# A change to a kernel

A Trainium2 kernel in Tile for eight cores. Each change is traced through the code before it is run; then its result is given, and at the end why.

## The inputs

From the reference program:

~~~python
kernel_name = 'mk_xattn_ffn_d1_seqx_r2_6a3d5d'
~~~

The reference program's inputs, by name, type and shape, before any split over the cores:

~~~text
x: bfloat16 [2, 2048, 512]
ctx_1024: bfloat16 [2, 128, 512]
L0_xattn_Wq: bfloat16 [512, 512]
L0_xattn_Wk: bfloat16 [512, 512]
L0_xattn_Wv: bfloat16 [512, 512]
L0_xattn_Wo: bfloat16 [512, 512]
L0_xattn_gq: bfloat16 [32]
L0_xattn_bq: bfloat16 [32]
L0_xattn_gk: bfloat16 [32]
L0_xattn_bk: bfloat16 [32]
L0_ffn_Win: bfloat16 [512, 64]
L0_ffn_bin_: bfloat16 [64]
L0_ffn_W1: bfloat16 [64, 16]
L0_ffn_b1: bfloat16 [64, 16]
L0_ffn_W2: bfloat16 [64, 16]
L0_ffn_b2: bfloat16 [64]
L0_ffn_Wout: bfloat16 [64, 512]
L0_ffn_bout: bfloat16 [512]
~~~

## The kernel

This version passes the check below.

~~~python
import concourse.bass as bass
import concourse.tile as tile
from concourse import mybir
from concourse.libnrt import PhysicalAddress
from concourse.replica_groups import get_dma_mask_from_physical, logical_to_physical_core_id
BF = mybir.dt.bfloat16
F32 = mybir.dt.float32
ACT = mybir.ActivationFunctionType
ALU = mybir.AluOpType
AX = mybir.AxisListType
ENG = mybir.EngineType
D = 512
H = 16
HD = 32
KV = 128
M = 64
NT = 4
EPS = 1e-5
SCALE = 1.0 / float(HD) ** 0.5
BOUND = 30.0
ORDER = (
    "n10 cT consts na0 n11 cTe rl0 rx0 k ke na1 rl1 kc n30 ksq xT0 rx1 n12 n31 kv na2 n13 xT1 xTe0 gp kln kex "
    "xTe1 kn na3 kb q0 rl2 qh0 rx2 gpp fpp qe0 g4 nm2 n32 fpe gc q1 tm fpw gb vv tme fl vve qe1 c0 cs sq0 cse "
    "c1 xT2 sq1 v0 ln0 xTe2 ex0 kt kte v1 q2 cb vb qn0 ln1 ec qe2 n33 xT3 s0b s0a flp xTe3 sd ex1 e0b wt c2 "
    "sa0 flx q3 sq2 v2 wte qn1 sae0 vx av0b e0a qe3 r0b s1b s1a o0b ww sa2 ln2 av0a sa1 wwe sae2 sa3 c3 r0a "
    "e1b wwb sae1 av1b ex2 sae3 qn2 o0a sq3 wi0 e1a oT0 v3 r1b o1b ln3 ex3 oTe0 wi1 fpc s2b s2a e2a av1a sg0 "
    "qn3 r1a sc0 o1a e2b wo0 oT1 av2a fpool s3b s3a bn0 ba0 rsl0 oTe1 r2a x2e0 av2b rsx0 r2b sb0 wo1 sg1 o2a "
    "e3a st0 o2b bn1 oT2 e3b ste0 sc1 av3b h0 wi2 ba1 r3b oTe2 av3a wo2 hh0 x2e1 rsl1 r3a rsx1 g0 sb1 o3b o3a "
    "st1 oT3 gT0 fi0a f0a ste1 bn2 oTe3 ba2 fi0b h1 f0b y0a y0b rsl2 wi3 sg2 hh1 sc2 rsx2 wo3 sb2 x2e2 g1 st2 "
    "bn3 ste2 gT1 ba3 fi1a f1a rsl3 fi1b f1b h2 sg3 y1a y1b rsx3 sc3 fi2a sb3 st3 hh2 x2e3 ste3 g2 gT2 fi2b h3 "
    "fi3b f2a y2a f2b hh3 fi3a y2b g3 gT3 f3a f3b y3a y3b"
).split()
GROUPS = {"near": (1, 2, 3), "far": (4, 5, 6, 7)}
PIECES = [n for n in ORDER if n[0] == "y"]
ON_ACT = frozenset((
    "cTe ke xTe0 xTe1 qe0 qe1 ste0 oTe2 x2e1 sb1 gT0 ste1 oTe3 y0a y0b x2e2 gT1 y1a y1b sb3 ste3 gT2 y2a y2b "
    "gT3 y3b"
).split())
ON_POOL = frozenset((
    "n32 n33 qn1 qn2 qn3"
).split())
ON_F32 = frozenset((
    "xTe2 xTe3 oTe0"
).split())
HALVED = ""
POST = "oT oTe wi wo bn x2e ba rsl rsx sg sc sb st ste h hh g gT fi f y".split()
HEAT = {"": 9, "cT": 5, "k": 4}
def swapped(r):
    return (r & 1) | ((r & 2) << 1) | ((r & 4) >> 1)
def input_shard_spec():
    return {
        "x": ("core_b", ("core_a", "hbm"), None),
        "ctx_1024": ("core_b", None, None),
        "L0_xattn_Wk": (None, ("core_a", "hbm")),
        "L0_xattn_Wv": (None, ("core_a", "hbm")),
    }
def kernel(tc, ins, outs):
    nc = tc.nc
    out = outs[0]
    x = ins["x"]
    ctx = ins["ctx_1024"]
    xt_view = x[:, :, :].rearrange("b (p t) d -> p (b t) d", t=NT)
    out_view = out[:, :, :].rearrange("b (r p t) d -> p (b r) t d", t=NT, p=128)
    from contextlib import ExitStack
    with ExitStack() as es:
        const = es.enter_context(tc.tile_pool(name="const", bufs=1))
        work = es.enter_context(tc.tile_pool(name="work", bufs=NT))
        ps_s = es.enter_context(tc.tile_pool(name="ps_s", bufs=2, space=bass.MemoryType.PSUM))
        ps = es.enter_context(tc.tile_pool(name="ps", bufs=4, space=bass.MemoryType.PSUM))
        recvs = [const.tile([128, 8, NT, D], BF, name=f"recv{i}") for i in range(2)]
        ysends = [const.tile([128, NT, D], BF, name=f"ysend{i}") for i in range(2)]
        knall = const.tile([128, 8, 128], BF, name="knall")
        vall = const.tile([128, 8, 128], BF, name="vall")
        wwall = const.tile([128, 8, M], BF, name="wwall")
        cc = es.enter_context(tc.collective(replica_groups=[list(range(8))],
                                         shared_outs=[r[:] for r in recvs] + [knall[:], vall[:], wwall[:]],
                                         sems=2 * len(PIECES) + 4))
        nc.scalar.preload_act_table_set("natural_log_exp_and_others")
        x_sb = const.tile([128, NT, D], BF, name="x_sb")
        c_sb = const.tile([128, D], BF, name="c_sb")
        wk = const.tile([128, 4, 128], BF, name="wk")
        wq = const.tile([128, 4, D], BF, name="wq")
        wv = const.tile([128, 4, 128], BF, name="wv")
        wo = const.tile([128, 4, D], BF, name="wo")
        win = const.tile([128, 4, M], BF, name="win")
        wout = const.tile([M + 1, D], BF, name="wout")
        gv = const.tile([HD, 3], BF, name="gv")
        fp = const.tile([M, 50], BF, name="fp")
        def wview(n):
            return ins[n][:, :].rearrange("(k p) n -> p k n", p=128)
        nc.sync.dma_start(c_sb[:], ctx[0, :, :])
        nc.sync.dma_start(x_sb[:, 0], xt_view[:, 0])
        nc.sync.dma_start(wk[:], ins["L0_xattn_Wk"][:, :].rearrange("(p k) n -> p k n", k=4))
        nc.sync.dma_start(x_sb[:, 1], xt_view[:, 1])
        nc.sync.dma_start(x_sb[:, 2], xt_view[:, 2])
        for h in range(2):
            nc.sync.dma_start(wq[:, :, h * 256:(h + 1) * 256], wview("L0_xattn_Wq")[:, :, h * 256:(h + 1) * 256])
        nc.sync.dma_start(x_sb[:, 3], xt_view[:, 3])
        for i, n in enumerate(("gq", "gk", "bq")):
            nc.sync.dma_start(gv[:, i:i + 1], ins["L0_xattn_" + n][:].unsqueeze(1))
        nc.sync.dma_start(wv[:], ins["L0_xattn_Wv"][:, :].rearrange("(p k) n -> p k n", k=4))
        ident = const.tile([128, 128], BF, name="ident")
        blk = const.tile([128, 4, HD], BF, name="blk")
        dup = const.tile([M, 2, M], BF, name="dup")
        eye2 = const.tile([128, M], BF, name="eye2")
        mean = const.tile([128, 128], BF, name="mean")
        epst = const.tile([128, 1], F32, name="epst")
        gT4 = const.tile([M + 1, NT, 128], BF, name="gT4")
        zeros = const.tile([128, 128], BF, name="zeros")
        nc.vector.memset(zeros[:], 0.0)
        nc.vector.memset(epst[:], EPS)
        nc.vector.memset(blk[:], 1.0 / HD)
        nc.vector.memset(mean[:], 1.0 / D)
        nc.vector.memset(gT4[M:M + 1, :, :], 1.0)
        with tc.manual_schedule(engines={ENG.Pool}):
            nc.gpsimd.memset(ident[:], 1.0)
            nc.gpsimd.affine_select(out=ident[:], in_=ident[:], pattern=[[-1, 128]], compare_op=ALU.is_equal,
                                    fill=0.0, base=0, channel_multiplier=1)
            nc.gpsimd.affine_select(out=blk[:], in_=blk[:], pattern=[[-HD, 4], [0, HD]], compare_op=ALU.is_ge,
                                    fill=0.0, base=0, channel_multiplier=1)
            nc.gpsimd.affine_select(out=blk[:], in_=blk[:], pattern=[[HD, 4], [0, HD]], compare_op=ALU.is_ge,
                                    fill=0.0, base=HD - 1, channel_multiplier=-1)
            nc.gpsimd.dma_start(fp[:, 0:16], ins["L0_ffn_W1"][:, :])
            nc.gpsimd.dma_start(fp[:, 16:32], ins["L0_ffn_b1"][:, :])
            nc.gpsimd.dma_start(fp[:, 32:48], ins["L0_ffn_W2"][:, :])
            nc.gpsimd.dma_start(fp[:, 48:49], ins["L0_ffn_bin_"][:].unsqueeze(1))
            nc.gpsimd.dma_start(fp[:, 49:50], ins["L0_ffn_b2"][:].unsqueeze(1))
            nc.gpsimd.tensor_copy(dup[:], ident[0:M, 0:M].unsqueeze(1).to_broadcast([M, 2, M]))
            nc.gpsimd.tensor_tensor(eye2[:], ident[:, 0:M], ident[:, M:2 * M], ALU.add)
        blk2 = blk[:].rearrange("p a b -> p (a b)")
        cen = const.tile([128, 128], BF, name="cen")
        one = const.tile([HD, 1], BF, name="one")
        nc.vector.memset(one[:], 1.0)
        warm = ps_s.tile([128, 2, 4, 128], F32, name="warm", tag="s")
        def heat(n):
            for _ in range(n):
                nc.tensor.matmul(warm[:, 0, 0, :], zeros[:], zeros[:],
                                 start=True, stop=True)
        rep = const.tile([HD, 4, HD], BF, name="rep")
        gp = const.tile([HD, 2], BF, name="gp")
        gsq = const.tile([HD, 2], F32, name="gsq")
        gfl = const.tile([HD, 2], BF, name="gfl")
        flag = const.tile([1, 1], mybir.dt.int32, name="flag")
        g4 = const.tile([128, 2], F32, name="g4")
        gc = const.tile([128, 128], BF, name="gc")
        tmat = const.tile([128, 128], BF, name="tmat")
        gbsel = const.tile([128, 4], BF, name="gbsel")
        cT = const.tile([128, 4, 128], BF, name="cT")
        kT = const.tile([128, 128], BF, name="kT")
        kn = const.tile([128, 128], BF, name="kn")
        vloc = const.tile([128, 128], BF, name="vloc")
        kt = const.tile([128, 4, 128], BF, name="kt")
        ec = const.tile([128, H], F32, name="ec")
        vx = const.tile([128, H, HD + 1], BF, name="vx")
        pf = const.tile([128, 25], F32, name="pf")
        bb = const.tile([128, 8], F32, name="bb")
        w1e = const.tile([128, 8, 128], BF, name="w1e")
        nb1e = const.tile([128, 8, 128], BF, name="nb1e")
        w2sel = const.tile([128, 8, 128], BF, name="w2sel")
        nc.vector.memset(w2sel[:], 0.0)
        wb = const.tile([M, 16], F32, name="wb")
        gcon = const.tile([M, 1], F32, name="gcon")
        winc = const.tile([128, 4, M], BF, name="winc")
        mv1 = const.tile([128, NT, 2], F32, name="mv1")
        rs1 = const.tile([128, NT, 1], F32, name="rs1")
        nm1 = const.tile([128, NT, 1], F32, name="nm1")
        sd1 = const.tile([128, NT, 1], F32, name="sd1")
        wchT = const.tile([128, 4, 128], BF, name="wchT")
        wwl = const.tile([128, M], BF, name="wwl")
        out_set = [0]
        P = {}
        S = {}
        def psum(n, shape, dt=F32):
            P[n] = ps.tile(shape, dt, name="p_" + n, tag="m")
            return P[n]
        def sbuf(n, t, shape, dt=BF):
            S[n + t] = work.tile(shape, dt, name=n)
            return S[n + t]
        def evac(n, dst, src):
            if n in ON_ACT:
                nc.scalar.copy(dst, src)
            else:
                nc.vector.tensor_copy(dst, src)
        def transposes(n, en, src, ks):
            mm = en in ON_ACT or en in ON_F32
            p = psum(n, [128, len(ks), 128], F32 if mm else BF)
            for z, k in enumerate(ks):
                blk_k = src[:, k, :] if n == "cT" else src[:, k * 128:(k + 1) * 128]
                if mm:
                    nc.tensor.matmul(p[:, z, :], blk_k, ident[:], start=True, stop=True)
                else:
                    nc.tensor.transpose(p[:, z, :], blk_k, ident[:])
        def proj_T(n, w, rhsT, dts):
            if n not in P:
                psum(n, [128, 4, 128])
            for dt in dts:
                for k in range(4):
                    nc.tensor.matmul(P[n][:, dt, :], w[:, k, dt * 128:(dt + 1) * 128], rhsT[:, k, :],
                                     start=(k == 0), stop=(k == 3))
        def rsqrt_eps(dst, tmp, var):
            nc.scalar.activation(tmp, var, ACT.Ln, bias=epst[0:var.shape[0], 0:1])
            nc.scalar.activation(dst, tmp, ACT.Exp, scale=-0.5)
        def consts():
            nc.vector.tensor_tensor(cen[:], ident[:], blk2, ALU.subtract)
            nc.vector.tensor_copy(rep[:], ident[0:HD, 0:HD].unsqueeze(1).to_broadcast([HD, 4, HD]))
        def gp_():
            nc.vector.tensor_tensor(gp[:, 0:1], gv[:, 0:1], gv[:, 1:2], ALU.mult)
            nc.vector.tensor_tensor(gp[:, 1:2], gv[:, 2:3], gv[:, 1:2], ALU.mult)
        def fl():
            nc.gpsimd.tensor_tensor(gsq[:], gp[:], gp[:], ALU.mult)
            nc.gpsimd.tensor_scalar(gfl[:], gsq[:], BOUND * BOUND / HD, None, ALU.is_gt)
        def flp():
            p = psum("flp", [1, 1])
            for z in range(2):
                nc.tensor.matmul(p[:], one[:], gfl[:, z:z + 1], start=(z == 0), stop=(z == 1))
        def flx():
            nc.vector.tensor_copy(flag[:], P["flp"][:])
        def gpp():
            nc.tensor.matmul(psum("gpp", [128, 2])[:], rep[:].rearrange("p a b -> p (a b)"), gp[:],
                             start=True, stop=True)
        def g4_():
            nc.vector.tensor_copy(g4[:], P["gpp"][:])
        def gc_():
            nc.vector.tensor_scalar(gc[:], cen[:], g4[:, 0:1], None, ALU.mult)
        def gb_():
            nc.vector.tensor_scalar(gbsel[:], blk[:, :, 0], g4[:, 1:2], float(HD), ALU.mult, ALU.mult)
        def tm():
            nc.tensor.matmul(psum("tm", [128, 128])[:], cen[:], gc[:], start=True, stop=True)
        def tme():
            nc.vector.tensor_copy(tmat[:], P["tm"][:])
        def cT_():
            transposes("cT", "cTe", c_sb[:].rearrange("s (p k) -> s k p", k=4), range(4))
        def cTe():
            evac("cTe", cT[:], P["cT"][:])
        def k_():
            p = psum("k", [128, 128])
            for k in range(4):
                nc.tensor.matmul(p[:], wk[:, k, :], cT[:, k, :], start=(k == 0), stop=(k == 3))
        def ke():
            evac("ke", kT[:], P["k"][:])
        def kc():
            nc.tensor.matmul(psum("kc", [128, 128])[:], cen[:], kT[:], start=True, stop=True)
        def ksq():
            nc.scalar.activation(sbuf("sq", "k", [128, 128])[:], P["kc"][:], ACT.Square)
        def kv():
            nc.tensor.matmul(psum("kv", [128, 128])[:], blk2, S["sqk"][:], start=True, stop=True)
        def kln():
            nc.scalar.activation(sbuf("lnv", "k", [128, 128], F32)[:], P["kv"][:], ACT.Ln, bias=epst[:, 0:1])
        def kex():
            nc.scalar.activation(sbuf("rr", "k", [128, 128])[:], S["lnvk"][:], ACT.Exp, scale=-0.5)
        def kn_():
            nc.vector.tensor_tensor(kn[:], P["kc"][:], S["rrk"][:], ALU.mult)
        def share(dst, src, sem):
            inc = cc.remote_dma_broadcast_einops(dst[:], src[:], remote_sem=sem, repeat="R p f -> S p R f")
            cc.wait_inc(sem, inc, acquire=[dst[:]])
        def kb():
            share(knall, kn, cc.sems[2 * len(PIECES) + 1])
            nc.gpsimd.memset(wo[0:1, 0, 0:1], 0.0)
            nc.sync.dma_start(wo[:], wview("L0_xattn_Wo"))
            nc.sync.dma_start(win[:], wview("L0_ffn_Win"))
            nc.sync.dma_start(wout[0:M, :], ins["L0_ffn_Wout"][:, :])
            nc.sync.dma_start(wout[M:M + 1, :], ins["L0_ffn_bout"][:].unsqueeze(0))
        def vb():
            share(vall, vloc, cc.sems[2 * len(PIECES) + 2])
        def kt_():
            nc.tensor.matmul(psum("kt", [128, 2, 2, 128])[:], tmat[:],
                             knall[:].rearrange("p (a r) k -> p a r k", a=2)[:, :, bass.ds(b_pe * 2, 2), :],
                             start=True, stop=True)
        def kte():
            evac("kte", kt[:].rearrange("p (a r) k -> p a r k", a=2), P["kt"][:])
        def cb():
            p = psum("cb", [128, H])
            for dt in range(4):
                nc.tensor.matmul(p[:, dt * 4:dt * 4 + 4], knall[:, bass.ds(b_pe * 2 + dt // 2 * 4 + dt % 2, 1), :].squeeze(1), gbsel[:],
                                 start=True, stop=True)
        def ec_():
            nc.scalar.activation(ec[:], P["cb"][:], ACT.Exp, scale=SCALE)
        def vv():
            p = psum("vv", [128, 128])
            for k in range(4):
                nc.tensor.matmul(p[:], cT[:, k, :], wv[:, k, :], start=(k == 0), stop=(k == 3))
        def vve():
            evac("vve", vloc[:], P["vv"][:])
        def vbatch():
            v_ = vall[:].rearrange("p (a r) (h d) -> p a (r h) d", a=2, d=HD)[:, :, bass.ds(b_dve * 8, 8), :]
            return vx[:].rearrange("p (a j) d -> p a j d", a=2)[:, :, :, 0:HD], v_
        def vx_():
            dst, v_ = vbatch()
            nc.vector.tensor_tensor(dst, v_, ec[:].rearrange("p (a j) -> p a j", a=2).unsqueeze(3).to_broadcast([128, 2, 8, HD]),
                                    ALU.mult)
            nc.vector.tensor_copy(vx[:, :, HD:HD + 1], ec[:].unsqueeze(2))
        def fpp():
            nc.tensor.matmul(psum("fpp", [128, 50])[:], dup[:].rearrange("p a b -> p (a b)"), fp[:],
                             start=True, stop=True)
        def fpe():
            p = P["fpp"]
            nc.vector.tensor_copy(pf[:, 24:25], p[:, 48:49])
            for jj in range(2):
                sl = slice(jj * M, (jj + 1) * M)
                nc.vector.tensor_copy(pf[sl, 0:24].rearrange("p (i j) -> p i j", i=3),
                                      p[sl, 0:48].rearrange("p (i j) -> p i j", i=3)[:, :, jj * 8:jj * 8 + 8])
        def fpw():
            nc.vector.scalar_tensor_tensor(bb[:], pf[:, 0:8], pf[:, 24:25], pf[:, 8:16], ALU.mult, ALU.add)
        def fpc():
            nc.vector.scalar_tensor_tensor(wb[:], fp[:, 0:16], pf[0:M, 24:25], fp[:, 16:32], ALU.mult, ALU.add)
            nc.vector.tensor_tensor(wb[:], wb[:], fp[:, 32:48], ALU.mult)
            nc.vector.tensor_reduce(gcon[:], wb[:], AX.X, ALU.add)
            nc.vector.tensor_tensor(gcon[:], gcon[:], fp[:, 49:50], ALU.add)
        def fpool():
            nc.gpsimd.tensor_copy(w1e[:], pf[:, 0:8].unsqueeze(2).to_broadcast([128, 8, 128]))
            nc.gpsimd.tensor_scalar(nb1e[:], bb[:].unsqueeze(2).to_broadcast([128, 8, 128]), -1.0, 0.0,
                                    ALU.mult, ALU.add)
            nc.gpsimd.tensor_tensor(w2sel[:, :, 0:M], eye2[:].unsqueeze(1).to_broadcast([128, 8, M]),
                                    pf[:, 16:24].unsqueeze(2).to_broadcast([128, 8, M]), ALU.mult)
        def cs_():
            p = psum("cs", [128, M])
            for k in range(4):
                nc.tensor.matmul(p[:], mean[:], win[:, k, :], start=(k == 0), stop=(k == 3))
        def cse():
            nc.vector.tensor_tensor(winc[:], win[:], P["cs"][:].unsqueeze(1).to_broadcast([128, 4, M]), ALU.subtract)
        def wt():
            transposes("wt", "wte", wo[:, bass.ds(pid_pe % 4, 1), :].squeeze(1), range(4))
        def wte():
            evac("wte", wchT[:], P["wt"][:])
        def ww():
            p = psum("ww", [128, M])
            for k in range(4):
                nc.tensor.matmul(p[:], wchT[:, k, :], winc[:, k, :], start=(k == 0), stop=(k == 3))
        def wwe():
            evac("wwe", wwl[:], P["ww"][:])
        def wwb():
            share(wwall, wwl, cc.sems[2 * len(PIECES) + 3])
        def sd():
            nc.gpsimd.tensor_scalar(sd1[:], mv1[:, :, 1:2], EPS, 0.0, ALU.add, ALU.add)
            nc.gpsimd.tensor_tensor(sd1[:], sd1[:], rs1[:], ALU.mult)
        def n1(t, i):
            nc.vector.bn_stats(sbuf("l1st", t, [128, 6], F32)[:], x_sb[:, i, :])
        def na(t, i):
            nc.vector.bn_aggr(mv1[:, i, :], S["l1st" + t][:])
        def rl(t, i):
            j = slice(i, NT if i == 2 else i + 1)
            nc.scalar.activation(rs1[:, j, :], mv1[:, j, 1:2], ACT.Ln, bias=epst[:, 0:1])
        def rx(t, i):
            j = slice(i, NT if i == 2 else i + 1)
            nc.scalar.activation(rs1[:, j, :], rs1[:, j, :], ACT.Exp, scale=-0.5)
        def nm(t, i):
            nc.gpsimd.tensor_tensor(nm1[:, 2:NT, :], mv1[:, 2:NT, 0:1], rs1[:, 2:NT, :], ALU.mult)
            nc.gpsimd.tensor_scalar(nm1[:, 2:NT, :], nm1[:, 2:NT, :], -1.0, 0.0, ALU.mult, ALU.add)
        def n3(t, i):
            xh = sbuf("xh", t, [128, D])
            if "n3" + t in ON_POOL:
                nc.gpsimd.tensor_scalar(xh[:], x_sb[:, i, :], rs1[:, i, :], nm1[:, i, :], ALU.mult, ALU.add)
            else:
                nc.vector.tensor_scalar(xh[:], x_sb[:, i, :], mv1[:, i, 0:1], rs1[:, i, :], ALU.subtract, ALU.mult)
        def xT(t, i):
            transposes("xT" + t, "xTe" + t, S["xh" + t], range(4))
        def xTe(t, i):
            evac("xTe" + t, sbuf("xT", t, [128, 4, 128])[:], P["xT" + t][:])
        def q(t, i):
            proj_T("q" + t, wq, S["xT" + t], range(2 if t == "0" else 4))
        def qh(t, i):
            proj_T("q" + t, wq, S["xT" + t], range(2, 4))
        def qe(t, i):
            evac("qe" + t, sbuf("qT", t, [128, 4, 128])[:], P["q" + t][:])
        def c(t, i):
            nc.tensor.matmul(psum("c" + t, [128, 4, 128])[:], cen[:], S["qT" + t][:], start=True, stop=True)
        def sq(t, i):
            nc.scalar.activation(sbuf("sq", t, [128, 4, 128])[:], P["c" + t][:], ACT.Square)
        def v(t, i):
            nc.tensor.matmul(psum("v" + t, [128, 4, 128])[:], blk2, S["sq" + t][:], start=True, stop=True)
        def ln(t, i):
            nc.scalar.activation(sbuf("lnv", t, [128, 4, 128], F32)[:], P["v" + t][:], ACT.Ln, bias=epst[:, 0:1])
        def ex(t, i):
            nc.scalar.activation(sbuf("rr", t, [128, 4, 128])[:], S["lnv" + t][:], ACT.Exp, scale=-0.5)
        def qn(t, i):
            e_ = nc.gpsimd if "qn" + t in ON_POOL else nc.vector
            e_.tensor_tensor(sbuf("qn", t, [128, 4, 128])[:], S["qT" + t][:], S["rr" + t][:], ALU.mult)
        def s(t, i, h):
            if h == "b":
                return
            ps4 = [ps_s.tile([128, 2, 4, 128], F32, name="p_s", tag="s") for _ in "ab"]
            P["s" + t + "a"], P["s" + t + "b"] = ps4
            for dt in range(4):
                for r in range(4):
                    nc.tensor.matmul(ps4[r // 2][:, r % 2, dt, :], kt[r * HD:(r + 1) * HD, dt, :],
                                     S["qn" + t][r * HD:(r + 1) * HD, dt, :], start=True, stop=True)
        def e(t, i, h):
            nc.scalar.activation(sbuf("pr" + h, t, [128, 2, 4, 128])[:], P["s" + t + h][:], ACT.Exp, scale=SCALE)
        def av(t, i, h):
            p = psum("av" + t + h, [128, 2, 4, HD + 1])
            for rr in range(2):
                r = "ab".index(h) * 2 + rr
                for dt in range(4):
                    nc.tensor.matmul(p[:, rr, dt, :], S["pr" + h + t][:, rr, dt, :], vx[:, dt * 4 + r, :],
                                     start=True, stop=True)
        def r(t, i, h):
            nc.vector.reciprocal(sbuf("rd" + h, t, [128, 2, 4, 1], F32)[:], P["av" + t + h][:, :, :, HD:HD + 1])
        def o(t, i, h):
            if "o" + t not in S:
                sbuf("o", t, [128, H, HD])
            ov = S["o" + t][:].rearrange("p (a r) d -> p r a d", r=4)
            r0 = "ab".index(h) * 2
            nc.vector.tensor_tensor(ov[:, r0:r0 + 2], P["av" + t + h][:, :, :, 0:HD],
                                    S["rd" + h + t][:].to_broadcast([128, 2, 4, HD]), ALU.mult)
        def half(h, n):
            return range(n) if h is None else range("ab".index(h) * n // 2, ("ab".index(h) + 1) * n // 2)
        def halved(t):
            return t in HALVED and not out_set[0]
        def cols(h):
            return slice(half(h, D)[0], half(h, D)[-1] + 1)
        def oT(t, i, h=None):
            n = t + (h or "")
            transposes("oT" + n, "oTe" + n, S["o" + t][:].rearrange("p h d -> p (h d)"), half(h, 4))
        def oTe(t, i, h=None):
            n = t + (h or "")
            evac("oTe" + n, sbuf("oT", n, [128, len(half(h, 4)), 128])[:], P["oT" + n][:])
        def wi(t, i, h=None):
            p = psum("wo" + t + (h or ""), [128, len(half(h, D))])
            nc.tensor.matmul(p[:], ident[:], x_sb[:, i, cols(h)], start=True, stop=False)
        def wo_(t, i, h=None):
            for k in range(4):
                oTk = S["oT" + t][:, k, :] if h is None else S["oT" + t + "ab"[k // 2]][:, k % 2, :]
                nc.tensor.matmul(P["wo" + t + (h or "")][:], oTk, wo[:, k, cols(h)], start=False, stop=(k == 3))
        def x2e(t, i, h=None):
            if "x2" + t not in S:
                sbuf("x2", t, [128, D])
            evac("x2e" + t + (h or ""), S["x2" + t][:, cols(h)], P["wo" + t + (h or "")][:])
        def bn(t, i, h=None):
            if "l2st" + t not in S:
                sbuf("l2st", t, [128, 2, 6], F32)
            nc.vector.bn_stats(S["l2st" + t][:, 1 if h == "b" else 0, :], P["wo" + t + (h or "")][:])
        def ba(t, i):
            st_ = S["l2st" + t][:, 0:2 if halved(t) else 1, :]
            nc.vector.bn_aggr(sbuf("mv", t, [128, 2], F32)[:], st_)
        def rsl(t, i):
            nc.scalar.activation(sbuf("rs", t, [128, 1], F32)[:], S["mv" + t][:, 1:2], ACT.Ln, bias=epst[:, 0:1])
        def rsx(t, i):
            nc.scalar.activation(S["rs" + t][:], S["rs" + t][:], ACT.Exp, scale=-0.5)
        def sa(t, i):
            p = psum("sa" + t, [128, M])
            for k in range(4):
                nc.tensor.matmul(p[:], S["xT" + t][:, k, :], winc[:, k, :], start=(k == 0), stop=(k == 3))
        def sae(t, i):
            nc.vector.tensor_scalar(sbuf("sae", t, [128, M], F32)[:], P["sa" + t][:], sd1[:, i, :], None, ALU.mult)
        def sg(t, i):
            p = psum("sg" + t, [128, M])
            for k in range(4):
                nc.tensor.matmul(p[:], S["oT" + t][:, k, :], wwall[:, k, :], start=(k == 0), stop=(k == 3))
        def sc(t, i):
            nc.vector.tensor_tensor(sbuf("sc", t, [128, M])[:], P["sg" + t][:], S["sae" + t][:], ALU.add)
        def sb(t, i):
            d = sbuf("sd", t, [128, 2, M])
            src = S["sc" + t][:].unsqueeze(1).to_broadcast([128, 2, M])
            if "sb" + t in ON_ACT:
                nc.scalar.activation(d[:], src, ACT.Copy, scale=S["rs" + t][:, 0:1])
            else:
                nc.vector.tensor_scalar(d[:], src, S["rs" + t][:, 0:1], None, ALU.mult)
        def st(t, i):
            nc.tensor.matmul(psum("st" + t, [128, 128])[:], S["sd" + t][:].rearrange("p a m -> p (a m)"),
                             ident[:], start=True, stop=True)
        def ste(t, i):
            evac("ste" + t, sbuf("sT", t, [128, 128])[:], P["st" + t][:])
        def h_(t, i, h=None):
            n = len(half(h, 8))
            j = slice(half(h, 8)[0], half(h, 8)[-1] + 1)
            nc.vector.tensor_tensor(sbuf("h", t + (h or ""), [128, n, 128])[:],
                                    S["sT" + t][:].unsqueeze(1).to_broadcast([128, n, 128]), w1e[:, j, :], ALU.mult)
        def hh(t, i, h=None):
            n = t + (h or "")
            j = slice(half(h, 8)[0], half(h, 8)[-1] + 1)
            nc.vector.tensor_tensor(S["h" + n][:], S["h" + n][:], nb1e[:, j, :], ALU.max)
        def g(t, i, h=None):
            if "g" + t not in P:
                psum("g" + t, [128, 128])
            for z, j in enumerate(half(h, 8)):
                nc.tensor.matmul(P["g" + t][:], w2sel[:, j, :], S["h" + t + (h or "")][:, z, :],
                                 start=(j == 0), stop=(j == 7))
        def gT_(t, i):
            if "gT" + t in ON_ACT:
                nc.scalar.activation(gT4[0:M, i, :], P["g" + t][0:M, :], ACT.Identity, bias=gcon[:, 0:1])
            else:
                nc.vector.tensor_scalar(gT4[0:M, i, :], P["g" + t][0:M, :], gcon[:, 0:1], None, ALU.add)
        def fi(t, i, h=None):
            p = psum("f" + t + (h or ""), [128, len(half(h, D))])
            nc.tensor.matmul(p[:], ident[:], S["x2" + t][:, cols(h)], start=True, stop=False)
        def f(t, i, h=None):
            nc.tensor.matmul(P["f" + t + (h or "")][:], gT4[:, i, :], wout[:, cols(h)], start=False, stop=True)
        def y(t, i, h=None):
            evac("y" + t + (h or ""), ysends[out_set[0]][:, i, cols(h)], P["f" + t + (h or "")][:])
        steps = dict(consts=consts, gp=gp_, fl=fl, flp=flp, flx=flx, gpp=gpp, g4=g4_, gc=gc_, gb=gb_, tm=tm, tme=tme, cT=cT_, cTe=cTe, k=k_,
                     ke=ke, kc=kc, ksq=ksq, kv=kv, kln=kln, kex=kex, kn=kn_, kb=kb, vb=vb, vve=vve, kt=kt_, kte=kte, cb=cb, ec=ec_, vv=vv,
                     vx=vx_, fpp=fpp, fpe=fpe, fpw=fpw, fpc=fpc, fpool=fpool, cs=cs_, cse=cse, wt=wt, wte=wte, ww=ww, wwe=wwe, wwb=wwb, sd=sd)
        tile_steps = dict(n1=n1, na=na, rl=rl, rx=rx, nm=nm, n3=n3, xT=xT, xTe=xTe, q=q, qh=qh, qe=qe, c=c, sq=sq, v=v, ln=ln,
                          ex=ex, qn=qn, s=s, e=e, av=av, r=r, o=o, oT=oT, oTe=oTe, wi=wi, wo=wo_, x2e=x2e, bn=bn,
                          ba=ba, rsl=rsl, rsx=rsx, sa=sa, sae=sae, sc=sc, sg=sg, sb=sb, st=st, ste=ste, h=h_, hh=hh, g=g,
                          gT=gT_, fi=fi, f=f, y=y)
        with tc.manual_schedule(engines={ENG.PE, ENG.Activation, ENG.DVE, ENG.Pool}):
            pid_pe = nc.tensor.partition_id()
            b_pe = (pid_pe // 2) % 2
            b_dve = (nc.vector.partition_id() // 2) % 2
            heat(HEAT[""])
            for name in ORDER:
                if name in steps:
                    steps[name]()
                elif name[-1] in "ab":
                    tile_steps[name[:-2]](name[-2], int(name[-2]), name[-1])
                else:
                    tile_steps[name[:-1]](name[-1], int(name[-1]))
                heat(HEAT.get(name, 0))
        def exchange(z0, pieces):
            recv, ysend = recvs[z0], ysends[z0]
            for arm in tc.SwitchCoreId([ENG.Pool, ENG.SP], n=256):
                lr = arm.logical % 8
                blk_ = swapped(lr)
                base = (arm.logical - lr) % 128
                def phys(rank):
                    return logical_to_physical_core_id(base + rank, arm.pa.node_id)
                def mask(rank):
                    return get_dma_mask_from_physical(phys(rank), phys(0))
                if lr == 0 and z0 == 0:
                    cc.wait_entry_barrier(synchronizes=[])
                def incs(g):
                    return sum(bin(mask(swapped(o))).count("1") for o in GROUPS[g])
                def send(t, h, sem):
                    pa = PhysicalAddress.from_phys(phys(0), node_id=arm.pa.node_id)
                    cc.remote_dma(recv[:, blk_, t, cols(h)], ysend[:, t, cols(h)], remote_sem=cc.sems[sem],
                                  pid=pa.pnc, routing_id=pa.rid, dma_engine_mask=mask(lr))
                if z0:
                    sem = 2 * len(PIECES)
                    if lr != 0:
                        send(slice(0, NT), None, sem)
                        continue
                    cc.wait_inc(cc.sems[sem], sum(incs(g) for g in GROUPS), acquire=[recv[:, 1:8]])
                    nc.sync.dma_start(out_view[:, 0], ysend[:])
                    nc.sync.dma_start(out_view[:, 1:8].rearrange("p r t d -> p r (t d)"),
                                      recv[:, 1:8].rearrange("p r t d -> p r (t d)"))
                    continue
                j = 0
                for t, parts in pieces:
                    if lr == 0:
                        nc.sync.dma_start(out_view[:, 0, t], ysend[:, t])
                        for k, (h, g) in enumerate((h, g) for h in parts for g in GROUPS):
                            rows = slice(GROUPS[g][0], GROUPS[g][-1] + 1)
                            cc.wait_inc(cc.sems[j + k], incs(g), acquire=[recv[:, rows, t, cols(h)]])
                            nc.sync.dma_start(out_view[:, rows, t, cols(h)], recv[:, rows, t, cols(h)])
                    else:
                        for k, h in enumerate(parts):
                            send(t, h, j + 2 * k + (blk_ in GROUPS["far"]))
                    j += 2 * len(parts)
        parts_of = {}
        for n in PIECES:
            parts_of.setdefault(int(n[1]), []).append(n[2:] or None)
        exchange(0, list(parts_of.items()))
        unsafe = nc.values_load(flag[0:1, 0:1], min_val=0, max_val=2 * HD)
        with tc.If(unsafe > 0):
            out_set[0] = 1
            gbB = const.tile([128, 128], BF, name="gbB")
            nc.vector.tensor_copy(gbB[:], g4[:, 1:2].to_broadcast([128, 128]))
            kng = const.tile([128, 4, 128], BF, name="kng")
            nc.vector.tensor_copy(kng[:].rearrange("p (a r) k -> p a r k", a=2),
                                  knall[:].rearrange("p (a r) k -> p a r k", a=2)[:, :, bass.ds(b_dve * 2, 2), :])
            nc.vector.tensor_copy(*vbatch())
            for i in range(NT):
                t = str(i)
                sbuf("o", t, [128, H, HD])
                ov = S["o" + t][:].rearrange("p (a r) d -> p r a d", r=4)
                for r_ in range(4):
                    sm = psum("sm", [128, 4, 128])
                    rows = slice(r_ * HD, (r_ + 1) * HD)
                    for dt in range(4):
                        nc.tensor.matmul(sm[:, dt, :], S["qn" + t][rows, dt, :], kt[rows, dt, :], start=True, stop=False)
                        nc.tensor.matmul(sm[:, dt, :], gbB[rows, :], kng[rows, dt, :], start=False, stop=True)
                    mx = work.tile([128, 4, 1], F32, name="mx")
                    nc.vector.tensor_reduce(mx[:, :, 0], sm[:], AX.X, ALU.max)
                    sd_ = work.tile([128, 4, 128], F32, name="sd_")
                    nc.vector.tensor_tensor(sd_[:], sm[:], mx[:].to_broadcast([128, 4, 128]), ALU.subtract)
                    pm = work.tile([128, 4, 128], BF, name="pm")
                    nc.scalar.activation(pm[:], sd_[:], ACT.Exp, scale=SCALE)
                    den = work.tile([128, 4, 1], F32, name="den")
                    nc.vector.tensor_reduce(den[:, :, 0], pm[:], AX.X, ALU.add)
                    nc.vector.reciprocal(den[:], den[:])
                    pt = psum("pt", [128, 4, 128], BF)
                    for dt in range(4):
                        nc.tensor.transpose(pt[:, dt, :], pm[:, dt, :], ident[:])
                    pT = work.tile([128, 4, 128], BF, name="pT")
                    nc.vector.tensor_copy(pT[:], pt[:])
                    av_ = psum("avm", [128, 4, HD])
                    for dt in range(4):
                        nc.tensor.matmul(av_[:, dt, :], pT[:, dt, :], vx[:, dt * 4 + r_, 0:HD], start=True, stop=True)
                    nc.vector.tensor_tensor(ov[:, r_], av_[:], den[:].to_broadcast([128, 4, HD]), ALU.mult)
                for key in ("x2", "l2st"):
                    S.pop(key + t)
                P.pop("g" + t)
                for name in POST:
                    tile_steps[name](t, i)
            exchange(1, [])
~~~

## The check

Each version is built for the chip and then run in the instruction-level simulator with its race detector on. The run must end, and the outputs must be finite and agree with the reference within bounds. A version can fail by a data race, a semaphore race, a deadlock, NaN or inf, wrong values, a read of memory that it has not written, or a refusal by the build. The simulator fills memory that was never written with NaN and refuses most reads of bytes that still belong to an earlier tile. Tile gives a tile its slot at its first write; tiles of one tag take their slots in the order in which the code first writes them, while other ready work may be reordered; a deadlock over slots is found when the kernel is built. The race detector takes semaphore waits and drains, with what follows from them, as order. Queue order serves between TensorE's matmuls and transposes, except in the row-tile case below; on another engine it does not order a compute instruction's write after an earlier compute instruction's read, whatever the distance. It also counts as data races, when nothing orders them, two engines on one PSUM bank and 32-partition quadrant, reads included; two matmuls from different row tiles of one tiling mode into one bank and quadrant; and two Pool instructions in which different Q7 cores both read or both write the same 16 partitions, the cores being counted from each operand's start partition. A wait on an engine's compute instruction covers its earlier compute instructions. Most reads of SBUF or PSUM bytes last written under another tensor's name are refused, padding included.

## Change 1, to the kernel above

~~~diff
--- before.py
+++ after.py
@@ -19,28 +19,27 @@
 SCALE = 1.0 / float(HD) ** 0.5
 BOUND = 30.0
 ORDER = (
-    "n10 cT consts na0 n11 cTe rl0 rx0 k ke na1 rl1 kc n30 ksq xT0 rx1 n12 n31 kv na2 n13 xT1 xTe0 gp kln kex "
-    "xTe1 kn na3 kb q0 rl2 qh0 rx2 gpp fpp qe0 g4 nm2 n32 fpe gc q1 tm fpw gb vv tme fl vve qe1 c0 cs sq0 cse "
-    "c1 xT2 sq1 v0 ln0 xTe2 ex0 kt kte v1 q2 cb vb qn0 ln1 ec qe2 n33 xT3 s0b s0a flp xTe3 sd ex1 e0b wt c2 "
-    "sa0 flx q3 sq2 v2 wte qn1 sae0 vx av0b e0a qe3 r0b s1b s1a o0b ww sa2 ln2 av0a sa1 wwe sae2 sa3 c3 r0a "
-    "e1b wwb sae1 av1b ex2 sae3 qn2 o0a sq3 wi0 e1a oT0 v3 r1b o1b ln3 ex3 oTe0 wi1 fpc s2b s2a e2a av1a sg0 "
-    "qn3 r1a sc0 o1a e2b wo0 oT1 av2a fpool s3b s3a bn0 ba0 rsl0 oTe1 r2a x2e0 av2b rsx0 r2b sb0 wo1 sg1 o2a "
-    "e3a st0 o2b bn1 oT2 e3b ste0 sc1 av3b h0 wi2 ba1 r3b oTe2 av3a wo2 hh0 x2e1 rsl1 r3a rsx1 g0 sb1 o3b o3a "
-    "st1 oT3 gT0 fi0a f0a ste1 bn2 oTe3 ba2 fi0b h1 f0b y0a y0b rsl2 wi3 sg2 hh1 sc2 rsx2 wo3 sb2 x2e2 g1 st2 "
-    "bn3 ste2 gT1 ba3 fi1a f1a rsl3 fi1b f1b h2 sg3 y1a y1b rsx3 sc3 fi2a sb3 st3 hh2 x2e3 ste3 g2 gT2 fi2b h3 "
-    "fi3b f2a y2a f2b hh3 fi3a y2b g3 gT3 f3a f3b y3a y3b"
+    "n10 cT na0 cTe k rl0 n11 rx0 na1 rl1 rx1 consts n30 n31 xT0 xT1 ke kc xTe0 n12 n13 ksq q0 kv xTe1 qh0 na2 "
+    "q1 kln na3 qe0 gp kex gpp rl2 rx2 kn g4 nm2 qe1 gc kb n32 c0 sq0 vv vve cs c1 tm sq1 cse v0 ln0 ex0 tme "
+    "xT2 fl vb kt gb v1 xTe2 kte cb ln1 ex1 qn0 q2 s0b n33 ec s0a e0b qn1 xT3 qe2 xTe3 fpp c2 wt vx q3 sq2 v2 "
+    "fpe av0b e0a wte ln2 sd s1b qe3 s1a av0a r0b flp fpw o0b flx ww sa0 wi0 r0a wwe sa1 sae0 o0a sae1 c3 oT0 "
+    "wwb e1a ex2 qn2 av1a e1b sq3 oTe0 s2b fpc r1a s2a e2b av1b r1b o1a sg0 wo0 v3 o1b sc0 bn0 oT1 e2a ln3 "
+    "av2b oTe1 ba0 r2b av2a wi1 fpool r2a ex3 o2a rsl0 wo1 o2b sg1 rsx0 sb0 bn1 x2e0 st0 sc1 ba1 qn3 ste0 oT2 "
+    "s3b s3a wi2 h0 sa2 oTe2 rsl1 sae2 sg2 x2e1 wo2 rsx1 sc2 sb1 e3a hh0 st1 bn2 av3a r3a ba2 ste1 o3a fi0a "
+    "e3b rsl2 g0 gT0 av3b rsx2 h1 f0a x2e2 fi0b r3b f0b sb2 wi3 y0a st2 y0b ste2 o3b hh1 oT3 oTe3 fi1a g1 gT1 "
+    "wo3 f1a fi1b h2 f1b y1a hh2 g2 y1b bn3 gT2 sa3 sg3 fi2a ba3 f2a sae3 rsl3 fi2b f2b rsx3 sc3 x2e3 sb3 st3 "
+    "y2b y2a ste3 fi3a fi3b h3 hh3 g3 gT3 f3a y3a f3b y3b"
 ).split()
 GROUPS = {"near": (1, 2, 3), "far": (4, 5, 6, 7)}
 PIECES = [n for n in ORDER if n[0] == "y"]
 ON_ACT = frozenset((
-    "cTe ke xTe0 xTe1 qe0 qe1 ste0 oTe2 x2e1 sb1 gT0 ste1 oTe3 y0a y0b x2e2 gT1 y1a y1b sb3 ste3 gT2 y2a y2b "
-    "gT3 y3b"
+    "cTe ke xTe1 qe1 x2e0 ste0 oTe2 x2e1 ste1 gT0 x2e2 y0a y0b ste2 oTe3 gT1 y1a y1b gT2 sb3 y2a ste3 y3b"
 ).split())
 ON_POOL = frozenset((
-    "n32 n33 qn1 qn2 qn3"
+    "n32 n33 qn1 qn3"
 ).split())
 ON_F32 = frozenset((
-    "xTe2 xTe3 oTe0"
+    "oTe0"
 ).split())
 HALVED = ""
 POST = "oT oTe wi wo bn x2e ba rsl rsx sg sc sb st ste h hh g gT fi f y".split()
@@ -88,17 +87,17 @@
         fp = const.tile([M, 50], BF, name="fp")
         def wview(n):
             return ins[n][:, :].rearrange("(k p) n -> p k n", p=128)
+        nc.sync.dma_start(x_sb[:, 0], xt_view[:, 0])
         nc.sync.dma_start(c_sb[:], ctx[0, :, :])
-        nc.sync.dma_start(x_sb[:, 0], xt_view[:, 0])
-        nc.sync.dma_start(wk[:], ins["L0_xattn_Wk"][:, :].rearrange("(p k) n -> p k n", k=4))
         nc.sync.dma_start(x_sb[:, 1], xt_view[:, 1])
-        nc.sync.dma_start(x_sb[:, 2], xt_view[:, 2])
         for h in range(2):
             nc.sync.dma_start(wq[:, :, h * 256:(h + 1) * 256], wview("L0_xattn_Wq")[:, :, h * 256:(h + 1) * 256])
+        nc.sync.dma_start(wk[:], ins["L0_xattn_Wk"][:, :].rearrange("(p k) n -> p k n", k=4))
+        nc.sync.dma_start(x_sb[:, 2], xt_view[:, 2])
+        nc.sync.dma_start(wv[:], ins["L0_xattn_Wv"][:, :].rearrange("(p k) n -> p k n", k=4))
         nc.sync.dma_start(x_sb[:, 3], xt_view[:, 3])
         for i, n in enumerate(("gq", "gk", "bq")):
             nc.sync.dma_start(gv[:, i:i + 1], ins["L0_xattn_" + n][:].unsqueeze(1))
-        nc.sync.dma_start(wv[:], ins["L0_xattn_Wv"][:, :].rearrange("(p k) n -> p k n", k=4))
         ident = const.tile([128, 128], BF, name="ident")
         blk = const.tile([128, 4, HD], BF, name="blk")
         dup = const.tile([M, 2, M], BF, name="dup")
~~~

### Trace

1. The hunks in order.
- `ORDER` is re-sequenced with the same step names. This touches the engine programs of PE, Activation, DVE and Pool, PSUM tags "m" (`ps`, 4 bufs) and "s" (`ps_s`, 2 bufs), and the `work` tags.
- `PIECES` follows `ORDER`; its tail now reads y2b before y2a.
- `ON_ACT` loses xTe0, qe0, sb1, gT3 and y2b and gains x2e0 and ste2.
- `ON_POOL` loses qn2. `ON_F32` loses xTe2 and xTe3.
- The loads of x_sb, c_sb, wq, wk and wv are re-sequenced on `nc.sync`; their regions are unchanged.

2. Does every step find its inputs already written earlier in `ORDER`? Front part:
- cT, cTe, k and ke come before kc; consts (cen, rep) comes before kc and gpp.
- rx0 precedes n30 and rx1 precedes n31. xTe0 precedes q0; q0 and qh0 precede qe0; xTe1 precedes q1.
- ksq, kv, kln, kex, kn, kb stand in that sequence.
- na2 and na3 precede rl2, which reads `mv1[:, 2:4]`. Then come rx2, nm2, n32 and n33, and `sd` follows later.
- gp, gpp, g4, gc, tm, tme precede kt, and gb precedes cb.
- kb issues the `wo` and `win` loads before cs and wt.
- vve precedes vb; ec and vb precede vx.
Each input has its writer in front of it.

3. The same for tiles 0 to 3.
- e0b and vx precede av0b, and e0a precedes av0a. e1a, av1a, e1b, av1b are in order, as are e2b, e2a, av2b, av2a and e3a, av3a, e3b, av3b.
- Each `r` stands between its `av` and its `o`. Both `o` halves stand before oT0, oT1, oT2 and oT3.
- ww follows wte and cse, and wwe, wwb precede sg0. fpe, fpw, fpool precede h0; fpc precedes gT0.
- For tile 3, the tightest: wi3, oT3, oTe3, wo3, bn3, ba3, rsl3, rsx3; sa3, sg3, sae3, sc3, x2e3, sb3, st3, ste3, h3, hh3, g3, gT3, f3a. fi3a and fi3b follow x2e3.
- f1a stands after gT1 and fi1a; f2a after gT2 and fi2a.
No lookup in `S` or `P` is early.

4. Can tag "m" need a fifth slot and deadlock? Each tile is counted from its first matmul to its last reader.
- Early: {xT1, kc, q0, kv} = 4. xTe1 frees one before q1, giving {kc, q0, kv, q1} = 4. kln frees kv and qe0 frees q0, so gpp is third.
- Then c0, vv, and {cs, c1, tm} = 3; {xT2, kt, v1} = 3.
- Middle: {fpp, c2, wt, q3} = 4; sq2 frees c2 before v2 (4); fpe frees fpp before av0b (4). After wte, ln2 and qe3 only av0b is left.
- {av0b, av0a, flp} = 3. After o0b and flx: av0a, ww, sa0, wo0 = 4; wwe frees one before sa1 (4). sae0, o0a and sae1 leave wo0.
- {wo0, c3, oT0, av1a} = 4. sq3 and oTe0 leave two before av1b. o1a leaves {wo0, av1b}; sg0 and v3 bring 4; o1b and sc0 leave two before oT1.

5. The count continued.
- ln3 frees v3 before av2b and oTe1 frees oT1 before av2a; wi1 gives {wo0, av2b, av2a, wo1} = 4. o2a and o2b precede sg1. x2e0 frees wo0 before st0, giving 3.
- {wo1, oT2, wo2, sa2} = 4; oTe2 and sae2 precede sg2, and x2e1 and sc2 precede st1.
- x2e2 precedes fi0b, and wi3 gives {f0a, av3b, f0b, wo3} = 4. y0a precedes st2 (4). y0b, ste2 and o3b leave wo3.
- Late: {wo3, sa3, sg3, f2a} = 4; sae3 precedes fi2b (4). sc3 and x2e3 precede st3 (3). y2b, y2a and ste3 empty the tag before fi3a.
The maximum is 4, and every release waited for lies earlier in program order, so no slot cycle appears.

6. Tag "s": `warm` holds one of two slots until the heat after k, before s0b. Each `s…a` step writes both tiles, so both earlier exps must come first: e0b and e0a precede s1a; e1a and e1b precede s2a; e2b and e2a precede s3a. Each `r` still writes its own 2 KiB bank, so the row tiles do not meet in a bank.

7. `work` tags with a fifth tile in `ORDER`: sq, lnv and rr each have tile "k" plus 0 to 3. sqk ends at kv, lnvk at kex, rrk at kn, all far before sq3, ln3 and ex3. These close.

8. Pool program order: nm2, kb, n32, fl, vb, n33, qn1, sd, wwb, fpool, qn3. Could a `cc.wait_inc` in `share` stop Pool while a peer's send needs later Pool work? kn needs nothing after kb. vloc needs vv, which stands on PE before xT2, so even n32 is not in front of it. wwl needs PE up to ww, which covers s1a (qn1, earlier on Pool), xT3 (n33, earlier) and no fpool or qn3. No cross-core cycle forms. cs waits for the `win` load issued after kb, and kb depends on nothing after cs.

9. Engine moves. xT0, xT2 and xT3 now use `nc.tensor.transpose` into a BF tile. The Trainium skill says such a transpose writes the input dtype and that unit-step, even runs land in place; each run is 128 long. VectorE reads PSUM in any dtype, so the evacuations are legal. x2e0 on ScalarE and bn0 on VectorE read one bank, but Tile orders two engines on one bank. gT3 takes the `nc.vector.tensor_scalar` arm with one PSUM tensor and `gcon` as a [64,1] pointer scalar, which is legal. sb1 on VectorE reads SBUF only. qn2 on VectorE starts both inputs at partition 0.

10. Does y2b before y2a mismatch the exchange semaphores? `parts_of[2]` becomes ["b", "a"] with j = 8. The receiver waits on j+k over h then g: b-near 8, b-far 9, a-near 10, a-far 11. The sender uses `j + 2 * k + far`: b 8 or 9, a 10 or 11. These agree, and both sides come from the same list.

11. Loads: wq halves, wk, wv and the x_sb slices go to disjoint tiles or columns, each before its readers in code, with Tile's waits per access. The `If` path reuses POST and live `qn` tiles, with `P.pop("g" + t)` still finding its keys.

12. Weighing: the riskiest change is the PSUM rotation, which touches four live tiles many times; the counts in steps 4 and 5 close it with every freeing reader placed ahead. The reversed y2 pieces close by the shared indexing. No fault was found, so the forecast is a pass.

Verdict before the run: it passes the check (chance of passing: 90 in 100).

### Result

The version passed the check.

## Why change 1 passed

A near version read memory that it had not written, or went out of bounds:

~~~text
concourse.bass_interp.WorkerFailure: Worker process crashed during simulation: 1 (exit code 1), 2 (exit code 1), 3 (exit code 1), 4 (exit code 1), 5 (exit code 1), 6 (exit code 1), 7 (exit code 1), 8 (exit code 1)
Worker 1 raised RuntimeError: Attempt to read data for sbuf tensor win_123 (id: 19) accessed memory that's uninitialized
(The other workers' errors are in this exception's `raised`, and on stderr.)
~~~

From that version to this one (the hunks that bear on the fault; 2 others are left out):

~~~diff
--- before.py
+++ after.py
@@ -20,19 +20,19 @@
 BOUND = 30.0
 ORDER = (
-    "cT n10 cTe k na0 n11 rl0 na1 rx0 n30 ke xT0 consts rl1 rx1 kc ksq n31 xTe0 n12 xT1 n13 xTe1 gp q0 kv na2 "
-    "kln kex qh0 na3 q1 rl2 qe0 gpp rx2 qe1 fl kn g4 cs c0 vv sq0 nm2 c1 sq1 cse gc tm gb vve tme kb n32 v0 "
-    "xT2 kt ln0 v1 cb ex0 xTe2 kte q2 ec flp ln1 n33 qn0 s0b s0a xT3 ex1 fpp vb qe2 e0b c2 sd flx xTe3 fpe wt "
-    "qn1 wte q3 sq2 fpw v2 ww e0a ln2 vx s1b s1a e1a qe3 wwe av0a ex2 r0a sa1 sa0 wwb fpool sae1 sae0 av0b r0b "
-    "o0a sa2 av1a sae2 o0b qn2 r1a c3 e1b wi0 oT0 s2b s2a o1a sq3 av1b oTe0 v3 fpc r1b wo0 o1b e2b av2b ln3 "
-    "e2a r2b oT1 o2b oTe1 ex3 wi1 av2a sg0 bn0 wo1 r2a ba0 rsl0 rsx0 x2e0 sc0 o2a oT2 sb0 qn3 st0 bn1 sg1 ste0 "
-    "s3b oTe2 sc1 ba1 s3a sa3 h0 rsl1 x2e1 rsx1 wi2 e3b sg2 e3a sae3 wo2 sc2 sb1 hh0 st1 av3b g0 bn2 r3b ste1 "
-    "av3a ba2 rsl2 gT0 o3b rsx2 x2e2 fi0a f0a y0a h1 r3a sb2 o3a fi0b f0b st2 y0b ste2 hh1 fi1a oT3 oTe3 wi3 "
-    "g1 h2 wo3 hh2 gT1 f1a bn3 fi1b f1b y1a g2 ba3 y1b sg3 gT2 rsl3 fi2a sc3 f2a fi2b f2b rsx3 x2e3 y2b sb3 "
-    "st3 fi3a y2a ste3 h3 fi3b hh3 g3 gT3 f3a f3b y3b y3a"
+    "n10 cT na0 cTe k rl0 n11 rx0 na1 rl1 rx1 consts n30 n31 xT0 xT1 ke kc xTe0 n12 n13 ksq q0 kv xTe1 qh0 na2 "
+    "q1 kln na3 qe0 gp kex gpp rl2 rx2 kn g4 nm2 qe1 gc kb n32 c0 sq0 vv vve cs c1 tm sq1 cse v0 ln0 ex0 tme "
+    "xT2 fl vb kt gb v1 xTe2 kte cb ln1 ex1 qn0 q2 s0b n33 ec s0a e0b qn1 xT3 qe2 xTe3 fpp c2 wt vx q3 sq2 v2 "
+    "fpe av0b e0a wte ln2 sd s1b qe3 s1a av0a r0b flp fpw o0b flx ww sa0 wi0 r0a wwe sa1 sae0 o0a sae1 c3 oT0 "
+    "wwb e1a ex2 qn2 av1a e1b sq3 oTe0 s2b fpc r1a s2a e2b av1b r1b o1a sg0 wo0 v3 o1b sc0 bn0 oT1 e2a ln3 "
+    "av2b oTe1 ba0 r2b av2a wi1 fpool r2a ex3 o2a rsl0 wo1 o2b sg1 rsx0 sb0 bn1 x2e0 st0 sc1 ba1 qn3 ste0 oT2 "
+    "s3b s3a wi2 h0 sa2 oTe2 rsl1 sae2 sg2 x2e1 wo2 rsx1 sc2 sb1 e3a hh0 st1 bn2 av3a r3a ba2 ste1 o3a fi0a "
+    "e3b rsl2 g0 gT0 av3b rsx2 h1 f0a x2e2 fi0b r3b f0b sb2 wi3 y0a st2 y0b ste2 o3b hh1 oT3 oTe3 fi1a g1 gT1 "
+    "wo3 f1a fi1b h2 f1b y1a hh2 g2 y1b bn3 gT2 sa3 sg3 fi2a ba3 f2a sae3 rsl3 fi2b f2b rsx3 sc3 x2e3 sb3 st3 "
+    "y2b y2a ste3 fi3a fi3b h3 hh3 g3 gT3 f3a y3a f3b y3b"
 ).split()
 GROUPS = {"near": (1, 2, 3), "far": (4, 5, 6, 7)}
 PIECES = [n for n in ORDER if n[0] == "y"]
 ON_ACT = frozenset((
-    "cTe ke xTe1 qe1 oTe1 x2e0 ste0 oTe2 x2e1 ste1 gT0 x2e2 y0a y0b ste2 oTe3 gT1 y1a y1b sb3 y2a ste3 gT3 y3b"
+    "cTe ke xTe1 qe1 x2e0 ste0 oTe2 x2e1 ste1 gT0 x2e2 y0a y0b ste2 oTe3 gT1 y1a y1b gT2 sb3 y2a ste3 y3b"
 ).split())
 ON_POOL = frozenset((
~~~

The new `ORDER` could most easily have broken on a step placed ahead of the step that fills its operand. `win` is loaded inside the step `kb`, by `nc.sync.dma_start(win[:], wview("L0_ffn_Win"))`; its readers are `cs`, through `win[:, k, :]`, then `cse` and, by way of `winc`, `ww` and `sa`.

In the passing `ORDER` the run is `gc kb n32 c0 sq0 vv vve cs`, so the load is traced before the first read. Tile records the read-after-write dependency and makes the matmul wait for the DMA.

In the near version's `ORDER` the run is `fl kn g4 cs c0 vv sq0 nm2 c1 sq1 cse gc tm gb vve tme kb`. There `cs` and `cse` stand ahead of `kb`. Nothing has written `win` when `cs` is traced, so no dependency on the load exists; the later load can only be held behind the read. The message names `win_123` as uninitialized, which fits. It does not name the instruction; `cs` is likely, being the first reader.

The deciding rule comes from the code and the language's dependency tracking: a reader waits only for writes traced before it. The other two hunks are not printed; the line above the diff counts them as not bearing on the fault.

The trace in hindsight. Step 2 decided it: "`kb` issues the `wo` and `win` loads before cs and wt" holds the order the near version lacks: there `kb` stands ahead of `wt` but behind `cs`. Step 12 ranks the PSUM rotation as riskiest, while the near run fell to the order step 2 had closed. Recounting steps 4 and 5 gives a peak of four "m" tiles, as stated, and the exp steps precede each reuse of tag "s". The semaphore numbers 8 to 11 for the swapped y2 pieces also hold. The pass settles, for the simulator, the doubts about slot cycles, cross-core cycles and the moved evacuations; chip behaviour was not run.

To carry over. When a step list that fixes the traced order is re-sequenced, find loads hidden inside steps, such as `win` in `kb`, and check that each stands before the first step that reads its tile.
